# A change to a kernel

A Trainium2 kernel in Tile. Each change is traced through the code before it is run; then its result is given, and at the end why.

## The inputs

The reference program's inputs, by name, type and shape:

~~~text
L0_attn_x: float32 [4, 1024, 256]
L0_attn_W_xproj: float32 [130, 256]
L0_attn_dt_bias: float32 [2]
L0_attn_A_log: float32 [2]
L0_attn_D: float32 [2]
L0_ffn_w1: float32 [256, 1024]
L0_ffn_b1: float32 [1024]
L0_ffn_w2: float32 [1024, 256]
L0_ffn_b2: float32 [256]
L1_attn_Wqkv: float32 [256, 768]
L1_attn_bqkv: float32 [768]
L1_attn_Wout: float32 [256, 256]
L1_attn_bout: float32 [256]
L1_attn_omega: float32 [2, 16, 16, 32]
L1_attn_quad_nodes: float32 [2]
L1_attn_quad_weights: float32 [2]
L1_ffn_router_w: float32 [8, 256]
L1_ffn_expert_bias: float32 [8]
L1_ffn_w1: float32 [8, 512, 256]
L1_ffn_w3: float32 [8, 512, 256]
L1_ffn_w2: float32 [8, 256, 512]
L1_ffn_sw1: float32 [2, 512, 256]
L1_ffn_sw3: float32 [2, 512, 256]
L1_ffn_sw2: float32 [2, 256, 512]
~~~

## The kernel

This version passes the check below. Parts that the changes do not touch are left out, as marked.

~~~python
from contextlib import ExitStack
import numpy as np
import concourse.bass as bass
import concourse.tile as tile
from concourse import mybir
from concourse._compat import with_exitstack
from concourse.masks import make_identity, make_lower_triangular, make_upper_triangular
F32 = mybir.dt.float32
AF = mybir.ActivationFunctionType
ALU = mybir.AluOpType
AX = mybir.AxisListType
NO_SYNC = mybir.DependencyInfo(mybir.DependencyClass.NoSync, mybir.DependencyReason.DATA)
P = 128
NB, T, D = 4, 1024, 256
TB = 512
NT = TB // P
NBLK = NB * T // TB
KC = D // P
NST, NH1 = 64, 2
HID0 = 1024
NH, HD, NF = 16, 16, 64
NPR = NH // 2
V1 = HD + 1
NE, NSH, HID = 8, 2, 512
NTOK = NB * T
NSLOT = (2 * NTOK + NE * (P - 1)) // P
LN_EPS = 1e-5
CLIP_LO = float(np.exp(-20.0))
_VEC = {}
# ... lines 30 to 32 left out
]:
    _VEC[_name] = slice(_at, _at + _n)
    _at += _n
NVEC = _at
NCOL = HID0 // P + 2
PAIRS = [(0, 2), (1, 3), (4, 6), (5, 7)]
@with_exitstack
def two_layers(ctx: ExitStack, tc: tile.TileContext, x, vecs, cols, wx, w1, w2, wqkv, wout, obd, rw, moe, out):
    nc = tc.nc
    const = ctx.enter_context(tc.tile_pool(name="const", bufs=1))
    dram = ctx.enter_context(tc.tile_pool(name="dram", bufs=1, space=bass.MemoryType.DRAM))
    xp = ctx.enter_context(tc.tile_pool(name="xp", bufs=1))
    xtp = ctx.enter_context(tc.tile_pool(name="xtp", bufs=NBLK))
    sm = ctx.enter_context(tc.tile_pool(name="sm", bufs=2))
    psum = ctx.enter_context(tc.tile_pool(name="psum", bufs=8, space=bass.MemoryType.PSUM))
    def bank(name):
        return psum.tile([P, 512], F32, tag="bank", name=name)
    xv = x.rearrange("b (n c p) d -> (b n) p c d", c=NT, p=P)
    xs = [xp.tile([P, NT, D], F32, tag=f"x{i}", name=f"x{i}") for i in range(NBLK)]
    att_pool = tc.tile_pool(name="att", bufs=1)
    att = att_pool.__enter__()
    wx_sb = const.tile([P, KC, 2 + 2 * NST], F32, name="wx_sb")
    vec = const.tile([P, NVEC], F32, name="vec")
    col = const.tile([P, NCOL], F32, name="col")
    wqkv_sb = att.tile([P, KC, 3 * D], F32, name="wqkv_sb")
    wout_sb = att.tile([P, KC, D], F32, name="wout_sb")
    obd_sb = att.tile([P, NPR, P], F32, name="obd_sb")
    rw_sb = const.tile([P, KC, NE], F32, name="rw_sb")
    nc.sync.dma_start(out=xs[0], in_=xv[0])
    nc.sync.dma_start(out=wx_sb, in_=wx)
    nc.sync.dma_start(out=vec, in_=vecs.partition_broadcast(P))
    for i in range(1, NBLK):
        nc.sync.dma_start(out=xs[i], in_=xv[i])
    ident = const.tile([P, P], F32, name="ident")
    make_identity(nc, ident)
    mask_le = const.tile([P, P], F32, name="mask_le")
    make_upper_triangular(nc, mask_le)
    mask_gt = const.tile([P, P], F32, name="mask_gt")
    make_lower_triangular(nc, mask_gt, diag=False)
    ones = const.tile([P, P], F32, name="ones")
    nc.gpsimd.memset(ones, 1.0)
    mask_lt = const.tile([P, P], F32, name="mask_lt")
    make_upper_triangular(nc, mask_lt, diag=False)
    rev = const.tile([P, NE], F32, name="rev")
    for e in range(NE):
        nc.gpsimd.memset(rev[:, e : e + 1], float(NE - e))
    xg = dram.tile([NSLOT * P, D], F32, name="xg")
    yg = dram.tile([NSLOT * P, D], F32, name="yg")
    neg_a = const.tile([P, NH1], F32, name="neg_a")
    nc.scalar.activation(neg_a, vec[:, _VEC["A_log"]], AF.Exp)
    nc.vector.tensor_scalar_mul(neg_a, neg_a, -1.0)
    d_plus = const.tile([P, NH1], F32, name="d_plus")
    nc.vector.tensor_scalar_add(d_plus, vec[:, _VEC["D"]], 1.0)
    def rsqrt(v, shape, tag):
        s = sm.tile(shape, F32, tag=f"{tag}_s", name=f"{tag}_s")
        nc.scalar.activation(s, v, AF.Sqrt)
        r = sm.tile(shape, F32, tag=f"{tag}_r", name=f"{tag}_r")
        nc.vector.reciprocal(r, s)
        nc.vector.tensor_mul(r, r, v)
        nc.vector.tensor_add(s, s, r)
        nc.vector.tensor_scalar_mul(s, s, 0.5)
        nc.vector.reciprocal(r, s)
        return r
    def transposed(i):
        t = xtp.tile([P, KC, TB], F32, tag="xT", name=f"xT{i}")
        for c in range(KC):
            ps = bank(f"ps_t{i}_{c}")
            for j in range(NT):
                nc.tensor.transpose(ps[:, j * P : (j + 1) * P], xs[i][:, j, c * P : (c + 1) * P], ident)
            if c == 0:
                nc.vector.tensor_copy(t[:, c, :], ps)
            else:
                nc.scalar.copy(t[:, c, :], ps)
        return t
    def layernorm(i):
        st = sm.tile([P, NT, 6], F32, tag="ln_st", name=f"ln_st{i}")
        mv = sm.tile([P, NT, 2], F32, tag="ln_mv", name=f"ln_mv{i}")
        v = sm.tile([P, NT], F32, tag="ln_v", name=f"ln_v{i}")
        for j in range(NT):
            nc.vector.bn_stats(st[:, j, :], xs[i][:, j, :])
            nc.vector.bn_aggr(mv[:, j, :], st[:, j, :])
        nc.vector.tensor_scalar_add(v, mv[:, :, 1], LN_EPS)
        r = rsqrt(v, [P, NT], "ln")
        for j in range(NT):
            nc.vector.tensor_scalar(
                xs[i][:, j, :], xs[i][:, j, :], mv[:, j, 0:1], r[:, j : j + 1], ALU.subtract, ALU.mult
            )
    xT = [None] * NBLK
    def in_turns(steps):
        steps = list(steps)
        while steps:
            steps = [g for g in steps if next(g, g) is not g]
    def ssd_block(i, wk, states):
# ... lines 126 to 129 left out
        bcT = wk.tile([NST, 2, TB], F32, tag="bcT", name=f"bcT{i}", bufs=2)
# ... lines 131 to 141 left out
        ps = bank(f"ps_dtb{i}").rearrange("p (j n) -> p j n", j=NT)
# ... lines 143 to 151 left out
        dtb = wk.tile([P, NT, NH1 + NST], F32, tag="dtb", name=f"dtb{i}", bufs=2)
        nc.scalar.copy(dtb, ps[:, :, : NH1 + NST])
        yield
        def small(tag):
            return sm.tile([P, NT, NH1], F32, tag=f"ssd_{tag}", name=f"ssd_{tag}{i}")
        z, e, w, w2, q, dt, a = (small(t) for t in ("z", "e", "w", "w2", "q", "dt", "a"))
        bias = vec[:, _VEC["dt_bias"]].unsqueeze(1).to_broadcast([P, NT, NH1])
        nc.vector.tensor_add(z, dtb[:, :, :NH1], bias)
        nc.vector.scalar_tensor_tensor(e, z, -1.0, z, ALU.mult, ALU.max)
        nc.scalar.activation(e, e, AF.Exp, scale=-1.0)
        nc.vector.tensor_scalar_add(w, e, 2.0)
        nc.vector.reciprocal(w, w)
# ... lines 164 to 173 left out
        ps = bank(f"ps_cum{i}")
# ... lines 175 to 178 left out
        ex = sm.tile([P, 3, NT, NH1], F32, tag="ssd_ex", name=f"ssd_ex{i}")
# ... lines 180 to 183 left out
        for j in range(NT):
# ... lines 185 to 188 left out
            am = wk.tile([P, NH1, P], F32, tag="am", name=f"am{i}_{j}", bufs=4)
# ... lines 190 to 192 left out
            sc = wk.tile([P, P], F32, tag="sc", name=f"sc{i}_{j}", bufs=4)
            nc.vector.tensor_mul(sc, ps[:, :P], mask_le)
            dec = wk.tile([P, NH1, P], F32, tag="dec", name=f"dec{i}_{j}", bufs=4)
            nc.scalar.activation(dec.rearrange("p h l -> p (h l)"), ps[:, P : (1 + NH1) * P], AF.Exp)
            wt = wk.tile([P, NH1, P], F32, tag="wt", name=f"wt{i}_{j}", bufs=4)
# ... lines 198 to 211 left out
            if not last:
                ps_s = bank(f"ps_s{i}_{j}")
                bs = wk.tile([P, NH1, NST], F32, tag="bs", name=f"bs{i}_{j}", bufs=4)
# ... lines 215 to 223 left out
                new = wk.tile([NST, NH1, P], F32, tag="state", name=f"state{i}_{j}", bufs=4)
# ... lines 225 to 249 left out
        xT[i] = transposed(i)
    def ffn_block(i, wk, w1_sb, w2_sb):
        hT = wk.tile([P, HID0 // P, TB], F32, tag="hT", name=f"hT{i}", bufs=2)
        for m in range(HID0 // P):
            ps = bank(f"ps_h{i}_{m}")
            for k in range(KC):
                nc.tensor.matmul(
                    ps, w1_sb[:, k, m * P : (m + 1) * P], xT[i][:, k, :], start=(k == 0), stop=(k == KC - 1)
                )
            nc.scalar.activation(hT[:, m, :], ps, AF.Gelu, bias=col[:, m : m + 1])
        yield
        b2 = vec[:, _VEC["b2"]].unsqueeze(1).to_broadcast([P, NT, D])
        nc.gpsimd.tensor_add(xs[i], xs[i], b2)
        for jj in range(NT // 2):
            ps = bank(f"ps_f{i}_{jj}").rearrange("p (s d) -> p s d", s=2)
            for s in range(2):
                j = 2 * jj + s
                for m in range(HID0 // P):
                    nc.tensor.matmul(
                        ps[:, s, :],
                        hT[:, m, j * P : (j + 1) * P],
                        w2_sb[:, m, :],
                        start=(m == 0),
                        stop=(m == HID0 // P - 1),
                    )
            nc.vector.tensor_add(xs[i][:, 2 * jj : 2 * jj + 2, :], ps, xs[i][:, 2 * jj : 2 * jj + 2, :])
        yield
        layernorm(i)
        yield
        xT[i] = transposed(i)
    def attn_block(i, wk, kv, fscale, fcap, fbias, csq):
        qk = wk.tile([P, NT, 2 * D], F32, tag="qk", name=f"qk{i}", bufs=2)
        sq = wk.tile([P, NT, 2 * D], F32, tag="qkT", name=f"sq{i}", bufs=1)
        v1 = wk.tile([P, NT, NH * V1], F32, tag="v1", name=f"v1{i}", bufs=2)
        v1h = v1.rearrange("p j (h e) -> p j h e", e=V1)
        nc.gpsimd.memset(v1h[:, :, :, HD : HD + 1], 1.0)
        bq = vec[:, _VEC["bqkv"]]
        for j in range(NT):
            tok = slice(j * P, (j + 1) * P)
            ps = [bank(f"ps_qkv{i}_{j}_{s}") for s in range(2)]
            for s, c0, n in ((0, 0, 2 * D), (1, 2 * D, D)):
                for k in range(KC):
# ... lines 292 to 306 left out
        ss = sm.tile([P, NT * 2 * NH], F32, tag="ss", name=f"ss{i}")
# ... lines 308 to 313 left out
        qkT = wk.tile([P, 4, TB], F32, tag="qkT", name=f"qkT{i}", bufs=1)
# ... lines 315 to 324 left out
        for f in range(NPR):
            for s, fts in ((1, kf), (0, qf)):
                ps = bank(f"ps_p{i}_{f}_{s}")
                nc.tensor.matmul(ps, obd_sb[:, f, :], qkT[:, 2 * s + f // 4, :], start=True, stop=True)
                ft = wk.tile([P, TB], F32, tag="qkf", name=f"{'qk'[s]}f{i}_{f}", bufs=4 * NPR)
# ... lines 330 to 332 left out
                if s == 0:
                    nc.vector.tensor_scalar(ft, ft, CLIP_LO, csq, ALU.max, ALU.mult)
                else:
                    nc.vector.tensor_scalar_max(ft, ft, CLIP_LO)
        yield
        bout = vec[:, _VEC["bout"]].unsqueeze(1).to_broadcast([P, NT, D])
        nc.gpsimd.tensor_add(xs[i], xs[i], bout)
        for j in range(NT):
            tok = slice(j * P, (j + 1) * P)
            first, last = i % 2 == 0 and j == 0, i % 2 == 1 and j == NT - 1
            sc = []
            for g in range(2):
# ... lines 345 to 352 left out
                t = wk.tile([P, 8, P], F32, tag="sc", name=f"sc{i}_{j}_{g}", bufs=2)
# ... lines 354 to 377 left out
            if not last:
                kt = wk.tile([P, NPR, P], F32, tag="kt", name=f"kt{i}_{j}", bufs=1)
# ... lines 380 to 397 left out
            den = sm.tile([P, NH], F32, tag="den", name=f"den{i}_{j}")
            nc.vector.tensor_scalar_max(den.unsqueeze(2), oh[:, :, HD : HD + 1], 1e-6)
            nc.vector.reciprocal(den, den)
            o = wk.tile([P, D], F32, tag="o", name=f"o{i}_{j}", bufs=2)
# ... lines 402 to 407 left out
            oT = wk.tile([P, KC, P], F32, tag="oT", name=f"oT{i}_{j}", bufs=2)
# ... lines 409 to 412 left out
            nc.vector.tensor_add(xs[i][:, j, :], ps[:, :D], xs[i][:, j, :])
            yield
        layernorm(i)
        yield
        xT[i] = transposed(i)
    def router(i):
        shape = [P, NT, NE]
        at = slice(i * NT, (i + 1) * NT)
        def small(tag, width=NE):
            return sm.tile([P, NT, width], F32, tag=f"rt_{tag}", name=f"rt_{tag}{i}")
        ps = bank(f"ps_r{i}")[:, : NT * NE].rearrange("p (j e) -> p j e", e=NE)
        for j in range(NT):
            for k in range(KC):
                nc.tensor.matmul(
                    ps[:, j, :], xT[i][:, k, j * P : (j + 1) * P], rw_sb[:, k, :], start=(k == 0), stop=(k == KC - 1)
                )
        lg = small("lg")
        nc.vector.tensor_add(lg, ps, vec[:, _VEC["rb"]].unsqueeze(1).to_broadcast(shape))
        revb = rev.unsqueeze(1).to_broadcast(shape)
        tops = []
        for n in range(2):
            m, eq, pos = small(f"m{n}", 1), small(f"eq{n}"), small(f"pos{n}", 1)
            nc.vector.tensor_reduce(m, lg, AX.X, ALU.max)
            nc.vector.tensor_tensor(eq, lg, m.to_broadcast(shape), ALU.is_equal)
            nc.vector.tensor_mul(eq, eq, revb)
            nc.vector.tensor_reduce(pos, eq, AX.X, ALU.max)
            nc.vector.tensor_tensor(hot[:, n, at, :], eq, pos.to_broadcast(shape), ALU.is_equal)
            if n == 0:
                nc.vector.scalar_tensor_tensor(lg, hot[:, 0, at, :], -3.0e38, lg, ALU.mult, ALU.add)
            tops.append(m)
        e, r = small("e", 1), small("r", 1)
        nc.vector.tensor_sub(e, tops[1], tops[0])
        nc.scalar.activation(e, e, AF.Exp)
        nc.vector.tensor_scalar_add(r, e, 1.0)
        nc.vector.reciprocal(wgt[:, 0, at].unsqueeze(2), r)
        nc.vector.tensor_mul(wgt[:, 1, at].unsqueeze(2), e, wgt[:, 0, at].unsqueeze(2))
        sel = small("sel")
        nc.vector.tensor_add(sel, hot[:, 0, at, :], hot[:, 1, at, :])
        for j in range(NT):
            t = i * NT + j
            nc.vector.tensor_add(ahead[:, t + 1, :], ahead[:, t, :], sel[:, j, :])
        ps = bank(f"ps_pl{i}")[:, : NT * NE]
        nc.tensor.matmul(ps, mask_lt, sel.rearrange("p j e -> p (j e)"), start=True, stop=False)
        nc.tensor.matmul(ps, ones, ahead[:, at, :].rearrange("p j e -> p (j e)"), start=False, stop=True)
        nc.vector.tensor_copy(place[:, at, :].rearrange("p j e -> p (j e)"), ps)
    def dispatch(wk):
        ps = bank("ps_n")[:, :NE]
        nc.tensor.matmul(ps, ones, ahead[:, NTOK // P, :], start=True, stop=True)
        n_e = sm.tile([P, NE], F32, name="n_e")
        nc.vector.tensor_copy(n_e, ps)
        full = wk.tile([P, NE, NTOK // P], F32, name="full")
        nc.vector.tensor_tensor(full, n_e.unsqueeze(2).to_broadcast([P, NE, NTOK // P]), step128, ALU.is_gt)
        run = [sm.tile([P, 2 * NE], F32, name=f"run{n}") for n in range(2)]
        for r in run:
            nc.vector.memset(r, 0.0)
        nc.vector.tensor_reduce(run[0][:, NE + 1 :], full[:, : NE - 1, :], AX.X, ALU.add)
        for s, n in enumerate((1, 2, 4)):
            a, b = run[s % 2], run[(s + 1) % 2]
            nc.vector.tensor_add(b[:, NE:], a[:, NE:], a[:, NE - n : 2 * NE - n])
        first = run[1][:, NE:]
        after = wk.tile([1, NSLOT, NE - 1], F32, name="after")
        nc.vector.tensor_tensor(
            after, tile_no[:, :, 1:], first[:1, 1:].unsqueeze(1).to_broadcast([1, NSLOT, NE - 1]), ALU.is_ge
        )
        own = wk.tile([1, NSLOT], F32, name="own")
        nc.vector.tensor_reduce(own, after, AX.X, ALU.add)
        nc.vector.tensor_copy(whose, own)
        base = sm.tile([P, NE], F32, name="base")
        nc.vector.tensor_scalar_mul(base, first, float(P))
        shape = [P, NTOK // P, NE]
        at = wk.tile(shape, F32, name="at")
        nc.vector.tensor_add(at, place, base.unsqueeze(1).to_broadcast(shape))
        for n in range(2):
            mine = wk.tile(shape, F32, tag="mine", name=f"mine{n}", bufs=2)
            nc.vector.tensor_mul(mine, hot[:, n], at)
            sf = wk.tile([P, NTOK // P], F32, tag="sf", name=f"sf{n}", bufs=2)
            nc.vector.tensor_reduce(sf, mine, AX.X, ALU.add)
            nc.vector.tensor_copy(slot[:, n, :], sf)
        for i in range(NBLK):
            for j in range(NT):
                for n in range(2):
                    t = i * NT + j
                    ins = nc.gpsimd.indirect_dma_start(
                        out=xg,
                        out_offset=bass.IndirectOffsetOnAxis(ap=slot[:, n, t : t + 1], axis=0),
                        in_=xs[i][:, j, :],
                        in_offset=None,
                    )
                    tc.declare_no_dep(ins.ins, group="sent", reason="disjoint rows")
                    tc.add_to_no_dep_group("sent", ins.ins)
    def shared_block(i, n, w, wk):
        gT = wk.tile([P, HID // P, TB], F32, tag="gT", name=f"gT{n}_{i}", bufs=2)
        for m in range(HID // P):
            ps = [bank(f"ps_g{n}_{i}_{m}_{s}") for s in range(2)]
            for s in range(2):
                for k in range(KC):
                    nc.tensor.matmul(
                        ps[s],
                        w[:, 2 * s + k, m * P : (m + 1) * P],
                        xT[i][:, k, :],
                        start=(k == 0),
                        stop=(k == KC - 1),
                    )
            sl = wk.tile([P, TB], F32, tag="sl", name=f"sl{n}_{i}_{m}", bufs=3)
            nc.scalar.activation(sl, ps[0], AF.Silu)
            nc.vector.tensor_mul(gT[:, m, :], sl, ps[1])
        w2e = w[:, 4:6, :].rearrange("p a (b d) -> p (a b) d", d=D)
        for j in range(NT):
            ps = bank(f"ps_e{n}_{i}_{j}")
            for m in range(HID // P):
                nc.tensor.matmul(
                    ps[:, :D], gT[:, m, j * P : (j + 1) * P], w2e[:, m, :], start=(m == 0), stop=(m == HID // P - 1)
                )
            x_j = xs[i][:, j, :]
            nc.vector.tensor_add(x_j, ps[:, :D], x_j)
    def slot_tile(s, w13, w2, wk, ends):
        (load,), (e,) = nc.values_load_multi_w_load_instructions(
            whose[:1, s : s + 1], engines=[mybir.EngineType.PE], min_val=0, max_val=NE - 1
        )
        if len(ends) > 1:
            tc.add_manual_dep(load.ins, ends[-2].name, NO_SYNC, reason="few registers")
        xe = wk.tile([P, D], F32, tag="xe", name=f"xe{s}", bufs=4)
        nc.sync.dma_start(out=xe, in_=xg[s * P : (s + 1) * P, :])
        ps = bank(f"ps_xe{s}")
        for c in range(KC):
            nc.tensor.transpose(ps[:, c * P : (c + 1) * P], xe[:, c * P : (c + 1) * P], ident)
        xeT = wk.tile([P, KC, P], F32, tag="xeT", name=f"xeT{s}", bufs=3)
        nc.scalar.copy(xeT.rearrange("p c t -> p (c t)"), ps[:, :D])
        pg = [bank(f"ps_ge{s}_{a}") for a in range(2)]
        for a in range(2):
            for k in range(KC):
                nc.tensor.matmul(
                    pg[a],
                    xeT[:, k, :],
                    w13[:, bass.ds(e * (4 * HID) + (2 * a + k) * HID, HID)],
                    start=(k == 0),
                    stop=(k == KC - 1),
                )
        se = wk.tile([P, HID], F32, tag="se", name=f"se{s}", bufs=2)
        nc.scalar.activation(se, pg[0], AF.Silu)
        ge = wk.tile([P, HID], F32, tag="ge", name=f"ge{s}", bufs=2)
        nc.vector.tensor_mul(ge, se, pg[1])
        ps = bank(f"ps_gT{s}")
        for m in range(HID // P):
            nc.tensor.transpose(ps[:, m * P : (m + 1) * P], ge[:, m * P : (m + 1) * P], ident)
        geT = wk.tile([P, HID // P, P], F32, tag="geT", name=f"geT{s}", bufs=2)
        nc.vector.tensor_copy(geT.rearrange("p m t -> p (m t)"), ps)
        ps = bank(f"ps_ye{s}")
        for m in range(HID // P):
            mm = nc.tensor.matmul(
                ps[:, :D],
                geT[:, m, :],
                w2[:, bass.ds(e * (2 * HID) + m * D, D)],
                start=(m == 0),
                stop=(m == HID // P - 1),
            )
        ends.append(mm.ins)
        ye = wk.tile([P, D], F32, tag="ye", name=f"ye{s}", bufs=3)
        nc.scalar.copy(ye, ps[:, :D])
        nc.sync.dma_start(out=yg[s * P : (s + 1) * P, :], in_=ye)
    def combine_block(i, wk):
        for j in range(NT):
            t = i * NT + j
            for n in range(2):
                y = wk.tile([P, D], F32, tag="y", name=f"y{t}_{n}", bufs=8)
                nc.gpsimd.indirect_dma_start(
                    out=y,
                    out_offset=None,
                    in_=yg,
                    in_offset=bass.IndirectOffsetOnAxis(ap=slot[:, n, t : t + 1], axis=0),
                )
                x_j = xs[i][:, j, :]
                nc.vector.scalar_tensor_tensor(x_j, y, wgt[:, n, t : t + 1], x_j, ALU.mult, ALU.add)
        layernorm(i)
        nc.sync.dma_start(out=out.rearrange("b (n c p) d -> (b n) p c d", c=NT, p=P)[i], in_=xs[i])
    with tc.tile_pool(name="z", bufs=1) as wk:
        zero = wk.tile([P, 1024], F32, name="zero")
        nc.gpsimd.memset(zero, 0.0)
        rows = xg.rearrange("(p n) d -> p (n d)", p=P)
        for c in range(0, NSLOT * D, 1024):
            n = min(1024, NSLOT * D - c)
            nc.scalar.dma_start(out=rows[:, c : c + n], in_=zero[:, :n])
    with tc.tile_pool(name="l0", bufs=1) as wk:
        w1_sb = wk.tile([P, KC, HID0], F32, name="w1_sb")
        w2_sb = wk.tile([P, HID0 // P, D], F32, name="w2_sb")
        nc.sync.dma_start(out=col, in_=cols)
        nc.sync.dma_start(out=w1_sb, in_=w1)
        nc.sync.dma_start(out=w2_sb, in_=w2)
        nc.sync.dma_start(out=wqkv_sb, in_=wqkv)
        nc.sync.dma_start(out=obd_sb, in_=obd)
        nc.sync.dma_start(out=wout_sb, in_=wout)
        nc.sync.dma_start(out=rw_sb, in_=rw)
        states = [None] * NB
        for pair in PAIRS:
            in_turns(ssd_block(i, wk, states) for i in pair)
        for pair in PAIRS:
            in_turns(ffn_block(i, wk, w1_sb, w2_sb) for i in pair)
    with tc.tile_pool(name="l1a", bufs=1) as wk:
        node, weight = col[:, NCOL - 2 : NCOL - 1], col[:, NCOL - 1 : NCOL]
        fscale = const.tile([P, 1], F32, name="fscale")
        fcap = const.tile([P, 1], F32, name="fcap")
        fbias = const.tile([P, 1], F32, name="fbias")
        csq = const.tile([P, 1], F32, name="csq")
        v, s, r = (sm.tile([P, 1], F32, tag=f"nd_{t}", name=f"nd_{t}") for t in "vsr")
# ... lines 617 to 627 left out
        for pair in PAIRS:
            for i in pair:
                if i % 2 == 0:
                    kvs[i // 2] = wk.tile([P, NPR, 2 * V1], F32, tag="kv", name=f"kv{i}", bufs=2)
                    nc.gpsimd.memset(kvs[i // 2], 0.0)
            in_turns(attn_block(i, wk, kvs[i // 2], fscale, fcap, fbias, csq) for i in pair)
    att_pool.__exit__(None, None, None)
    rt = ctx.enter_context(tc.tile_pool(name="rt", bufs=1))
    step128 = rt.tile([P, NE, NTOK // P], F32, name="step128")
    nc.gpsimd.iota(
        step128, [[0, NE], [P, NTOK // P]], base=0, channel_multiplier=0, allow_small_or_imprecise_dtypes=True
    )
    tile_no = rt.tile([1, NSLOT, NE], F32, name="tile_no")
    nc.gpsimd.iota(
        tile_no, [[1, NSLOT], [0, NE]], base=0, channel_multiplier=0, allow_small_or_imprecise_dtypes=True
    )
    hot = rt.tile([P, 2, NTOK // P, NE], F32, name="hot")
    wgt = rt.tile([P, 2, NTOK // P], F32, name="wgt")
    ahead = rt.tile([P, NTOK // P + 1, NE], F32, name="ahead")
    nc.gpsimd.memset(ahead[:, 0, :], 0.0)
    place = rt.tile([P, NTOK // P, NE], F32, name="place")
    slot = rt.tile([P, 2, NTOK // P], mybir.dt.int32, name="slot")
    whose = rt.tile([1, NSLOT], mybir.dt.int32, name="whose")
    with tc.tile_pool(name="l1w", bufs=1) as wk:
        w13 = wk.tile([P, NE * 4 * HID], F32, name="w13")
        for e in range(NE):
            nc.sync.dma_start(
                out=w13[:, e * 4 * HID : (e + 1) * 4 * HID], in_=moe[NSH + e, :, :4, :].rearrange("p a h -> p (a h)")
            )
        with tc.tile_pool(name="l1s", bufs=1) as ws:
            for i in range(NBLK):
                router(i)
            dispatch(ws)
            for n in range(NSH):
                w = ws.tile([P, 6, HID], F32, tag="w", name=f"w{n}", bufs=1)
                nc.sync.dma_start(out=w, in_=moe[n])
                for i in range(NBLK):
                    shared_block(i, n, w, ws)
        with tc.tile_pool(name="l1e", bufs=1) as ws:
            w2e = ws.tile([P, NE * 2 * HID], F32, name="w2e")
            for e in range(NE):
                nc.sync.dma_start(
                    out=w2e[:, e * 2 * HID : (e + 1) * 2 * HID],
                    in_=moe[NSH + e, :, 4:, :].rearrange("p a h -> p (a h)"),
                )
            ends = []
            for s in range(NSLOT):
                slot_tile(s, w13, w2e, ws, ends)
        with tc.tile_pool(name="l1c", bufs=1) as ws:
            for i in range(NBLK):
                combine_block(i, ws)
def _rows(w):
    w = np.asarray(w)
    return w.reshape(-1, P, w.shape[-1]).transpose(1, 0, 2)
def _layout(g):
    omega = g["L1_attn_omega"]
    obd = np.zeros((P, NPR, P), omega.dtype)
# ... lines 685 to 687 left out
    nodes, weights = (np.tile(np.repeat(g[f"L1_attn_quad_{k}"], 32), 2)[:, None] for k in ("nodes", "weights"))
    def expert(w1, w3, w2):
        return np.concatenate([_rows(w1.T), _rows(w3.T), _rows(w2.T).reshape(P, 2, HID)], axis=1)
    f = {k: g[f"L1_ffn_{k}"] for k in ("w1", "w3", "w2", "sw1", "sw3", "sw2")}
    moe = [expert(f["sw1"][i], f["sw3"][i], f["sw2"][i]) for i in range(NSH)]
# ... lines 693 to 711 left out
def kernel(**inputs):
# ... lines 713 to 716 left out
    args = [
        nc.dram_tensor(f"in_{k}", a.shape, mybir.dt.from_np(a.dtype), kind="ExternalInput").ap()
        for k, a in arrays.items()
    ]
    out = nc.dram_tensor("out", (NB, T, D), F32, kind="ExternalOutput").ap()
# ... lines 722 to 726 left out
~~~

## The check

Each version is built for the chip and then run in the instruction-level simulator with its race detector on. The run must end, and the outputs must be finite and agree with the reference within bounds. A version can fail by a data race, a semaphore race, a deadlock, NaN or inf, wrong values, a read of memory that it has not written, or a refusal by the build. The simulator fills memory that was never written with NaN and refuses most reads of bytes that still belong to an earlier tile. Tile gives a tile its slot at its first write; tiles of one tag take their slots in the order in which the code first writes them, while other ready work may be reordered; a deadlock over slots is found when the kernel is built.

## Change 1, to the kernel above

~~~diff
--- before.py
+++ after.py
@@ -34,6 +34,9 @@
     _VEC[_name] = slice(_at, _at + _n)
     _at += _n
 NVEC = _at
+NVEC0 = _VEC["bqkv"].start
+def _later(name):
+    return slice(_VEC[name].start - NVEC0, _VEC[name].stop - NVEC0)
 NCOL = HID0 // P + 2
 PAIRS = [(0, 2), (1, 3), (4, 6), (5, 7)]
 @with_exitstack
@@ -42,7 +45,9 @@
     const = ctx.enter_context(tc.tile_pool(name="const", bufs=1))
     dram = ctx.enter_context(tc.tile_pool(name="dram", bufs=1, space=bass.MemoryType.DRAM))
     xp = ctx.enter_context(tc.tile_pool(name="xp", bufs=1))
-    xtp = ctx.enter_context(tc.tile_pool(name="xtp", bufs=NBLK))
+    xtp = ctx.enter_context(tc.tile_pool(name="xtp", bufs=NBLK // 2))
+    xtq_pool = tc.tile_pool(name="xtq", bufs=NBLK // 2, side="right")
+    xtq = xtq_pool.__enter__()
     sm = ctx.enter_context(tc.tile_pool(name="sm", bufs=2))
     psum = ctx.enter_context(tc.tile_pool(name="psum", bufs=8, space=bass.MemoryType.PSUM))
     def bank(name):
@@ -51,8 +56,11 @@
     xs = [xp.tile([P, NT, D], F32, tag=f"x{i}", name=f"x{i}") for i in range(NBLK)]
     att_pool = tc.tile_pool(name="att", bufs=1)
     att = att_pool.__enter__()
-    wx_sb = const.tile([P, KC, 2 + 2 * NST], F32, name="wx_sb")
-    vec = const.tile([P, NVEC], F32, name="vec")
+    l0_pool = tc.tile_pool(name="l0", bufs=1)
+    wk = l0_pool.__enter__()
+    wx_sb = wk.tile([P, KC, 2 + 2 * NST], F32, name="wx_sb")
+    vec0 = wk.tile([P, NVEC0], F32, name="vec0")
+    vec = const.tile([P, NVEC - NVEC0], F32, name="vec")
     col = const.tile([P, NCOL], F32, name="col")
     wqkv_sb = att.tile([P, KC, 3 * D], F32, name="wqkv_sb")
     wout_sb = att.tile([P, KC, D], F32, name="wout_sb")
@@ -60,7 +68,7 @@
     rw_sb = const.tile([P, KC, NE], F32, name="rw_sb")
     nc.sync.dma_start(out=xs[0], in_=xv[0])
     nc.sync.dma_start(out=wx_sb, in_=wx)
-    nc.sync.dma_start(out=vec, in_=vecs.partition_broadcast(P))
+    nc.sync.dma_start(out=vec0, in_=vecs[:NVEC0].partition_broadcast(P))
     for i in range(1, NBLK):
         nc.sync.dma_start(out=xs[i], in_=xv[i])
     ident = const.tile([P, P], F32, name="ident")
@@ -78,11 +86,17 @@
         nc.gpsimd.memset(rev[:, e : e + 1], float(NE - e))
     xg = dram.tile([NSLOT * P, D], F32, name="xg")
     yg = dram.tile([NSLOT * P, D], F32, name="yg")
+    hot = const.tile([P, 2, NTOK // P, NE], F32, name="hot")
+    wgt = const.tile([P, 2, NTOK // P], F32, name="wgt")
+    ahead = const.tile([P, NTOK // P + 1, NE], F32, name="ahead")
+    nc.gpsimd.memset(ahead[:, 0, :], 0.0)
+    slot = const.tile([P, 2, NTOK // P], mybir.dt.int32, name="slot")
+    whose = const.tile([1, NSLOT], mybir.dt.int32, name="whose")
     neg_a = const.tile([P, NH1], F32, name="neg_a")
-    nc.scalar.activation(neg_a, vec[:, _VEC["A_log"]], AF.Exp)
+    nc.scalar.activation(neg_a, vec0[:, _VEC["A_log"]], AF.Exp)
     nc.vector.tensor_scalar_mul(neg_a, neg_a, -1.0)
     d_plus = const.tile([P, NH1], F32, name="d_plus")
-    nc.vector.tensor_scalar_add(d_plus, vec[:, _VEC["D"]], 1.0)
+    nc.vector.tensor_scalar_add(d_plus, vec0[:, _VEC["D"]], 1.0)
     def rsqrt(v, shape, tag):
         s = sm.tile(shape, F32, tag=f"{tag}_s", name=f"{tag}_s")
         nc.scalar.activation(s, v, AF.Sqrt)
@@ -94,7 +108,7 @@
         nc.vector.reciprocal(r, s)
         return r
     def transposed(i):
-        t = xtp.tile([P, KC, TB], F32, tag="xT", name=f"xT{i}")
+        t = (xtq if i < NBLK // 2 else xtp).tile([P, KC, TB], F32, tag="xT", name=f"xT{i}")
         for c in range(KC):
             ps = bank(f"ps_t{i}_{c}")
             for j in range(NT):
@@ -155,7 +169,7 @@
         def small(tag):
             return sm.tile([P, NT, NH1], F32, tag=f"ssd_{tag}", name=f"ssd_{tag}{i}")
         z, e, w, w2, q, dt, a = (small(t) for t in ("z", "e", "w", "w2", "q", "dt", "a"))
-        bias = vec[:, _VEC["dt_bias"]].unsqueeze(1).to_broadcast([P, NT, NH1])
+        bias = vec0[:, _VEC["dt_bias"]].unsqueeze(1).to_broadcast([P, NT, NH1])
         nc.vector.tensor_add(z, dtb[:, :, :NH1], bias)
         nc.vector.scalar_tensor_tensor(e, z, -1.0, z, ALU.mult, ALU.max)
         nc.scalar.activation(e, e, AF.Exp, scale=-1.0)
@@ -258,7 +272,7 @@
                 )
             nc.scalar.activation(hT[:, m, :], ps, AF.Gelu, bias=col[:, m : m + 1])
         yield
-        b2 = vec[:, _VEC["b2"]].unsqueeze(1).to_broadcast([P, NT, D])
+        b2 = vec0[:, _VEC["b2"]].unsqueeze(1).to_broadcast([P, NT, D])
         nc.gpsimd.tensor_add(xs[i], xs[i], b2)
         for jj in range(NT // 2):
             ps = bank(f"ps_f{i}_{jj}").rearrange("p (s d) -> p s d", s=2)
@@ -283,7 +297,7 @@
         v1 = wk.tile([P, NT, NH * V1], F32, tag="v1", name=f"v1{i}", bufs=2)
         v1h = v1.rearrange("p j (h e) -> p j h e", e=V1)
         nc.gpsimd.memset(v1h[:, :, :, HD : HD + 1], 1.0)
-        bq = vec[:, _VEC["bqkv"]]
+        bq = vec[:, _later("bqkv")]
         for j in range(NT):
             tok = slice(j * P, (j + 1) * P)
             ps = [bank(f"ps_qkv{i}_{j}_{s}") for s in range(2)]
@@ -335,7 +349,7 @@
                 else:
                     nc.vector.tensor_scalar_max(ft, ft, CLIP_LO)
         yield
-        bout = vec[:, _VEC["bout"]].unsqueeze(1).to_broadcast([P, NT, D])
+        bout = vec[:, _later("bout")].unsqueeze(1).to_broadcast([P, NT, D])
         nc.gpsimd.tensor_add(xs[i], xs[i], bout)
         for j in range(NT):
             tok = slice(j * P, (j + 1) * P)
@@ -415,6 +429,8 @@
         layernorm(i)
         yield
         xT[i] = transposed(i)
+        yield
+        router(i)
     def router(i):
         shape = [P, NT, NE]
         at = slice(i * NT, (i + 1) * NT)
@@ -427,7 +443,7 @@
                     ps[:, j, :], xT[i][:, k, j * P : (j + 1) * P], rw_sb[:, k, :], start=(k == 0), stop=(k == KC - 1)
                 )
         lg = small("lg")
-        nc.vector.tensor_add(lg, ps, vec[:, _VEC["rb"]].unsqueeze(1).to_broadcast(shape))
+        nc.vector.tensor_add(lg, ps, vec[:, _later("rb")].unsqueeze(1).to_broadcast(shape))
         revb = rev.unsqueeze(1).to_broadcast(shape)
         tops = []
         for n in range(2):
@@ -448,20 +464,34 @@
         nc.vector.tensor_mul(wgt[:, 1, at].unsqueeze(2), e, wgt[:, 0, at].unsqueeze(2))
         sel = small("sel")
         nc.vector.tensor_add(sel, hot[:, 0, at, :], hot[:, 1, at, :])
+        order = [b for pair in PAIRS for b in pair] + [NBLK]
+        after = order[order.index(i) + 1] * NT
         for j in range(NT):
             t = i * NT + j
-            nc.vector.tensor_add(ahead[:, t + 1, :], ahead[:, t, :], sel[:, j, :])
-        ps = bank(f"ps_pl{i}")[:, : NT * NE]
-        nc.tensor.matmul(ps, mask_lt, sel.rearrange("p j e -> p (j e)"), start=True, stop=False)
-        nc.tensor.matmul(ps, ones, ahead[:, at, :].rearrange("p j e -> p (j e)"), start=False, stop=True)
-        nc.vector.tensor_copy(place[:, at, :].rearrange("p j e -> p (j e)"), ps)
+            to = t + 1 if j < NT - 1 else after
+            nc.vector.tensor_add(ahead[:, to, :], ahead[:, t, :], sel[:, j, :])
     def dispatch(wk):
+        step128 = wk.tile([P, NTOK // P], F32, name="step128")
+        nc.gpsimd.iota(
+            step128, [[P, NTOK // P]], base=0, channel_multiplier=0, allow_small_or_imprecise_dtypes=True
+        )
+        tile_no = wk.tile([1, NSLOT], F32, name="tile_no")
+        nc.gpsimd.iota(tile_no, [[1, NSLOT]], base=0, channel_multiplier=0, allow_small_or_imprecise_dtypes=True)
+        shape = [P, NTOK // P, NE]
+        sel = wk.tile(shape, F32, name="sel")
+        nc.vector.tensor_add(sel, hot[:, 0], hot[:, 1])
+        place = bank("ps_pl")[:, : NTOK // P * NE]
+        nc.tensor.matmul(place, ones, ahead[:, : NTOK // P, :].rearrange("p j e -> p (j e)"), start=True, stop=False)
+        nc.tensor.matmul(place, mask_lt, sel.rearrange("p j e -> p (j e)"), start=False, stop=True)
         ps = bank("ps_n")[:, :NE]
         nc.tensor.matmul(ps, ones, ahead[:, NTOK // P, :], start=True, stop=True)
         n_e = sm.tile([P, NE], F32, name="n_e")
         nc.vector.tensor_copy(n_e, ps)
         full = wk.tile([P, NE, NTOK // P], F32, name="full")
-        nc.vector.tensor_tensor(full, n_e.unsqueeze(2).to_broadcast([P, NE, NTOK // P]), step128, ALU.is_gt)
+        wide = [P, NE, NTOK // P]
+        nc.vector.tensor_tensor(
+            full, n_e.unsqueeze(2).to_broadcast(wide), step128.unsqueeze(1).to_broadcast(wide), ALU.is_gt
+        )
         run = [sm.tile([P, 2 * NE], F32, name=f"run{n}") for n in range(2)]
         for r in run:
             nc.vector.memset(r, 0.0)
@@ -472,16 +502,18 @@
         first = run[1][:, NE:]
         after = wk.tile([1, NSLOT, NE - 1], F32, name="after")
         nc.vector.tensor_tensor(
-            after, tile_no[:, :, 1:], first[:1, 1:].unsqueeze(1).to_broadcast([1, NSLOT, NE - 1]), ALU.is_ge
+            after,
+            tile_no.unsqueeze(2).to_broadcast([1, NSLOT, NE - 1]),
+            first[:1, 1:].unsqueeze(1).to_broadcast([1, NSLOT, NE - 1]),
+            ALU.is_ge,
         )
         own = wk.tile([1, NSLOT], F32, name="own")
         nc.vector.tensor_reduce(own, after, AX.X, ALU.add)
         nc.vector.tensor_copy(whose, own)
         base = sm.tile([P, NE], F32, name="base")
         nc.vector.tensor_scalar_mul(base, first, float(P))
-        shape = [P, NTOK // P, NE]
         at = wk.tile(shape, F32, name="at")
-        nc.vector.tensor_add(at, place, base.unsqueeze(1).to_broadcast(shape))
+        nc.vector.tensor_add(at, place.rearrange("p (t e) -> p t e", e=NE), base.unsqueeze(1).to_broadcast(shape))
         for n in range(2):
             mine = wk.tile(shape, F32, tag="mine", name=f"mine{n}", bufs=2)
             nc.vector.tensor_mul(mine, hot[:, n], at)
@@ -500,76 +532,101 @@
                     )
                     tc.declare_no_dep(ins.ins, group="sent", reason="disjoint rows")
                     tc.add_to_no_dep_group("sent", ins.ins)
-    def shared_block(i, n, w, wk):
-        gT = wk.tile([P, HID // P, TB], F32, tag="gT", name=f"gT{n}_{i}", bufs=2)
-        for m in range(HID // P):
-            ps = [bank(f"ps_g{n}_{i}_{m}_{s}") for s in range(2)]
-            for s in range(2):
+    def shared_blocks(jobs, wk):
+        def hidden(i, n, w):
+            gT = wk.tile([P, HID // P, TB], F32, tag="gT", name=f"gT{n}_{i}", bufs=2)
+            for m in range(HID // P):
+                ps = [bank(f"ps_g{n}_{i}_{m}_{s}") for s in range(2)]
+                for s in range(2):
+                    for k in range(KC):
+                        nc.tensor.matmul(
+                            ps[s],
+                            w[:, 2 * s + k, m * P : (m + 1) * P],
+                            xT[i][:, k, :],
+                            start=(k == 0),
+                            stop=(k == KC - 1),
+                        )
+                sl = wk.tile([P, TB], F32, tag="sl", name=f"sl{n}_{i}_{m}", bufs=2)
+                nc.scalar.activation(sl, ps[0], AF.Silu)
+                nc.vector.tensor_mul(gT[:, m, :], sl, ps[1])
+            return gT
+        def output(i, n, w, gT):
+            w2e = w[:, 4:6, :].rearrange("p a (b d) -> p (a b) d", d=D)
+            for jj in range(NT // 2):
+                ps = bank(f"ps_e{n}_{i}_{jj}").rearrange("p (s d) -> p s d", s=2)
+                for s in range(2):
+                    j = 2 * jj + s
+                    for m in range(HID // P):
+                        nc.tensor.matmul(
+                            ps[:, s, :],
+                            gT[:, m, j * P : (j + 1) * P],
+                            w2e[:, m, :],
+                            start=(m == 0),
+                            stop=(m == HID // P - 1),
+                        )
+                x_j = xs[i][:, 2 * jj : 2 * jj + 2, :]
+                nc.vector.tensor_add(x_j, ps, x_j)
+        due = None
+        for job in jobs:
+            gT = hidden(*job)
+            if due:
+                output(*due)
+            due = (*job, gT)
+        output(*due)
+    def slot_tiles(w13, w2, wk):
+        xeT, ge, geT, of = {}, {}, {}, {}
+        def turn(s):
+            xe = wk.tile([P, D], F32, tag="xe", name=f"xe{s}", bufs=4)
+            nc.sync.dma_start(out=xe, in_=xg[s * P : (s + 1) * P, :])
+            ps = bank(f"ps_xe{s}")
+            for c in range(KC):
+                nc.tensor.transpose(ps[:, c * P : (c + 1) * P], xe[:, c * P : (c + 1) * P], ident)
+            xeT[s] = wk.tile([P, KC, P], F32, tag="xeT", name=f"xeT{s}", bufs=2)
+            nc.scalar.copy(xeT[s].rearrange("p c t -> p (c t)"), ps[:, :D])
+        def hidden(s):
+            e = of[s] = nc.tensor.value_load(whose[:1, s : s + 1], min_val=0, max_val=NE - 1)
+            pg = [bank(f"ps_ge{s}_{a}") for a in range(2)]
+            for a in range(2):
                 for k in range(KC):
                     nc.tensor.matmul(
-                        ps[s],
-                        w[:, 2 * s + k, m * P : (m + 1) * P],
-                        xT[i][:, k, :],
+                        pg[a],
+                        xeT[s][:, k, :],
+                        w13[:, bass.ds(e * (4 * HID) + (2 * a + k) * HID, HID)],
                         start=(k == 0),
                         stop=(k == KC - 1),
                     )
-            sl = wk.tile([P, TB], F32, tag="sl", name=f"sl{n}_{i}_{m}", bufs=3)
-            nc.scalar.activation(sl, ps[0], AF.Silu)
-            nc.vector.tensor_mul(gT[:, m, :], sl, ps[1])
-        w2e = w[:, 4:6, :].rearrange("p a (b d) -> p (a b) d", d=D)
-        for j in range(NT):
-            ps = bank(f"ps_e{n}_{i}_{j}")
+            se = wk.tile([P, HID], F32, tag="se", name=f"se{s}", bufs=2)
+            nc.scalar.activation(se, pg[0], AF.Silu)
+            ge[s] = wk.tile([P, HID], F32, tag="ge", name=f"ge{s}", bufs=2)
+            nc.vector.tensor_mul(ge[s], se, pg[1])
+        def turn_hidden(s):
+            ps = bank(f"ps_gT{s}")
+            for m in range(HID // P):
+                nc.tensor.transpose(ps[:, m * P : (m + 1) * P], ge[s][:, m * P : (m + 1) * P], ident)
+            geT[s] = wk.tile([P, HID // P, P], F32, tag="geT", name=f"geT{s}", bufs=2)
+            nc.vector.tensor_copy(geT[s].rearrange("p m t -> p (m t)"), ps)
+        def output(s):
+            ps = bank(f"ps_ye{s}")
             for m in range(HID // P):
                 nc.tensor.matmul(
-                    ps[:, :D], gT[:, m, j * P : (j + 1) * P], w2e[:, m, :], start=(m == 0), stop=(m == HID // P - 1)
-                )
-            x_j = xs[i][:, j, :]
-            nc.vector.tensor_add(x_j, ps[:, :D], x_j)
-    def slot_tile(s, w13, w2, wk, ends):
-        (load,), (e,) = nc.values_load_multi_w_load_instructions(
-            whose[:1, s : s + 1], engines=[mybir.EngineType.PE], min_val=0, max_val=NE - 1
-        )
-        if len(ends) > 1:
-            tc.add_manual_dep(load.ins, ends[-2].name, NO_SYNC, reason="few registers")
-        xe = wk.tile([P, D], F32, tag="xe", name=f"xe{s}", bufs=4)
-        nc.sync.dma_start(out=xe, in_=xg[s * P : (s + 1) * P, :])
-        ps = bank(f"ps_xe{s}")
-        for c in range(KC):
-            nc.tensor.transpose(ps[:, c * P : (c + 1) * P], xe[:, c * P : (c + 1) * P], ident)
-        xeT = wk.tile([P, KC, P], F32, tag="xeT", name=f"xeT{s}", bufs=3)
-        nc.scalar.copy(xeT.rearrange("p c t -> p (c t)"), ps[:, :D])
-        pg = [bank(f"ps_ge{s}_{a}") for a in range(2)]
-        for a in range(2):
-            for k in range(KC):
-                nc.tensor.matmul(
-                    pg[a],
-                    xeT[:, k, :],
-                    w13[:, bass.ds(e * (4 * HID) + (2 * a + k) * HID, HID)],
-                    start=(k == 0),
-                    stop=(k == KC - 1),
-                )
-        se = wk.tile([P, HID], F32, tag="se", name=f"se{s}", bufs=2)
-        nc.scalar.activation(se, pg[0], AF.Silu)
-        ge = wk.tile([P, HID], F32, tag="ge", name=f"ge{s}", bufs=2)
-        nc.vector.tensor_mul(ge, se, pg[1])
-        ps = bank(f"ps_gT{s}")
-        for m in range(HID // P):
-            nc.tensor.transpose(ps[:, m * P : (m + 1) * P], ge[:, m * P : (m + 1) * P], ident)
-        geT = wk.tile([P, HID // P, P], F32, tag="geT", name=f"geT{s}", bufs=2)
-        nc.vector.tensor_copy(geT.rearrange("p m t -> p (m t)"), ps)
-        ps = bank(f"ps_ye{s}")
-        for m in range(HID // P):
-            mm = nc.tensor.matmul(
-                ps[:, :D],
-                geT[:, m, :],
-                w2[:, bass.ds(e * (2 * HID) + m * D, D)],
-                start=(m == 0),
-                stop=(m == HID // P - 1),
-            )
-        ends.append(mm.ins)
-        ye = wk.tile([P, D], F32, tag="ye", name=f"ye{s}", bufs=3)
-        nc.scalar.copy(ye, ps[:, :D])
-        nc.sync.dma_start(out=yg[s * P : (s + 1) * P, :], in_=ye)
+                    ps[:, :D],
+                    geT[s][:, m, :],
+                    w2[:, bass.ds(of[s] * (2 * HID) + m * D, D)],
+                    start=(m == 0),
+                    stop=(m == HID // P - 1),
+                )
+            ye = wk.tile([P, D], F32, tag="ye", name=f"ye{s}", bufs=2)
+            nc.scalar.copy(ye, ps[:, :D])
+            nc.sync.dma_start(out=yg[s * P : (s + 1) * P, :], in_=ye)
+        turn(0)
+        for s in range(NSLOT):
+            hidden(s)
+            if s > 0:
+                output(s - 1)
+            if s < NSLOT - 1:
+                turn(s + 1)
+            turn_hidden(s)
+        output(NSLOT - 1)
     def combine_block(i, wk):
         for j in range(NT):
             t = i * NT + j
@@ -585,28 +642,29 @@
                 nc.vector.scalar_tensor_tensor(x_j, y, wgt[:, n, t : t + 1], x_j, ALU.mult, ALU.add)
         layernorm(i)
         nc.sync.dma_start(out=out.rearrange("b (n c p) d -> (b n) p c d", c=NT, p=P)[i], in_=xs[i])
-    with tc.tile_pool(name="z", bufs=1) as wk:
-        zero = wk.tile([P, 1024], F32, name="zero")
-        nc.gpsimd.memset(zero, 0.0)
-        rows = xg.rearrange("(p n) d -> p (n d)", p=P)
-        for c in range(0, NSLOT * D, 1024):
-            n = min(1024, NSLOT * D - c)
-            nc.scalar.dma_start(out=rows[:, c : c + n], in_=zero[:, :n])
-    with tc.tile_pool(name="l0", bufs=1) as wk:
-        w1_sb = wk.tile([P, KC, HID0], F32, name="w1_sb")
-        w2_sb = wk.tile([P, HID0 // P, D], F32, name="w2_sb")
-        nc.sync.dma_start(out=col, in_=cols)
-        nc.sync.dma_start(out=w1_sb, in_=w1)
-        nc.sync.dma_start(out=w2_sb, in_=w2)
-        nc.sync.dma_start(out=wqkv_sb, in_=wqkv)
-        nc.sync.dma_start(out=obd_sb, in_=obd)
-        nc.sync.dma_start(out=wout_sb, in_=wout)
-        nc.sync.dma_start(out=rw_sb, in_=rw)
-        states = [None] * NB
-        for pair in PAIRS:
-            in_turns(ssd_block(i, wk, states) for i in pair)
-        for pair in PAIRS:
-            in_turns(ffn_block(i, wk, w1_sb, w2_sb) for i in pair)
+    w1_sb = wk.tile([P, KC, HID0], F32, name="w1_sb")
+    w2_sb = wk.tile([P, HID0 // P, D], F32, name="w2_sb")
+    nc.sync.dma_start(out=col, in_=cols)
+    nc.sync.dma_start(out=w1_sb, in_=w1)
+    nc.sync.dma_start(out=w2_sb, in_=w2)
+    nc.sync.dma_start(out=vec, in_=vecs[NVEC0:].partition_broadcast(P))
+    nc.sync.dma_start(out=wqkv_sb, in_=wqkv)
+    nc.sync.dma_start(out=obd_sb, in_=obd)
+    nc.sync.dma_start(out=wout_sb, in_=wout)
+    nc.sync.dma_start(out=rw_sb, in_=rw)
+    states = [None] * NB
+    for pair in PAIRS:
+        in_turns(ssd_block(i, wk, states) for i in pair)
+    for pair in PAIRS:
+        in_turns(ffn_block(i, wk, w1_sb, w2_sb) for i in pair)
+        if pair is PAIRS[0]:
+            zero = wk.tile([P, 1024], F32, name="zero")
+            nc.gpsimd.memset(zero, 0.0)
+            rows = xg.rearrange("(p n) d -> p (n d)", p=P)
+            for c in range(0, NSLOT * D, 1024):
+                n = min(1024, NSLOT * D - c)
+                tc.keep_in_program_order(nc.scalar.dma_start(out=rows[:, c : c + n], in_=zero[:, :n]))
+    l0_pool.__exit__(None, None, None)
     with tc.tile_pool(name="l1a", bufs=1) as wk:
         node, weight = col[:, NCOL - 2 : NCOL - 1], col[:, NCOL - 1 : NCOL]
         fscale = const.tile([P, 1], F32, name="fscale")
@@ -632,50 +690,37 @@
                     nc.gpsimd.memset(kvs[i // 2], 0.0)
             in_turns(attn_block(i, wk, kvs[i // 2], fscale, fcap, fbias, csq) for i in pair)
     att_pool.__exit__(None, None, None)
-    rt = ctx.enter_context(tc.tile_pool(name="rt", bufs=1))
-    step128 = rt.tile([P, NE, NTOK // P], F32, name="step128")
-    nc.gpsimd.iota(
-        step128, [[0, NE], [P, NTOK // P]], base=0, channel_multiplier=0, allow_small_or_imprecise_dtypes=True
-    )
-    tile_no = rt.tile([1, NSLOT, NE], F32, name="tile_no")
-    nc.gpsimd.iota(
-        tile_no, [[1, NSLOT], [0, NE]], base=0, channel_multiplier=0, allow_small_or_imprecise_dtypes=True
-    )
-    hot = rt.tile([P, 2, NTOK // P, NE], F32, name="hot")
-    wgt = rt.tile([P, 2, NTOK // P], F32, name="wgt")
-    ahead = rt.tile([P, NTOK // P + 1, NE], F32, name="ahead")
-    nc.gpsimd.memset(ahead[:, 0, :], 0.0)
-    place = rt.tile([P, NTOK // P, NE], F32, name="place")
-    slot = rt.tile([P, 2, NTOK // P], mybir.dt.int32, name="slot")
-    whose = rt.tile([1, NSLOT], mybir.dt.int32, name="whose")
+    half = NBLK // 2
     with tc.tile_pool(name="l1w", bufs=1) as wk:
         w13 = wk.tile([P, NE * 4 * HID], F32, name="w13")
-        for e in range(NE):
-            nc.sync.dma_start(
-                out=w13[:, e * 4 * HID : (e + 1) * 4 * HID], in_=moe[NSH + e, :, :4, :].rearrange("p a h -> p (a h)")
-            )
-        with tc.tile_pool(name="l1s", bufs=1) as ws:
-            for i in range(NBLK):
-                router(i)
+        def shared_weights(pool):
+            w = [pool.tile([P, 6, HID], F32, tag="w", name=f"w{n}", bufs=NSH) for n in range(NSH)]
+            for n in range(NSH):
+                nc.sync.dma_start(out=w[n], in_=moe[n])
+            return w
+        with tc.tile_pool(name="l1s", bufs=1) as ws, tc.manual_schedule(engines={mybir.EngineType.PE}):
+            w = shared_weights(ws)
+            for e in range(NE):
+                nc.sync.dma_start(
+                    out=w13[:, e * 4 * HID : (e + 1) * 4 * HID],
+                    in_=moe[NSH + e, :, :4, :].rearrange("p a h -> p (a h)"),
+                )
             dispatch(ws)
-            for n in range(NSH):
-                w = ws.tile([P, 6, HID], F32, tag="w", name=f"w{n}", bufs=1)
-                nc.sync.dma_start(out=w, in_=moe[n])
-                for i in range(NBLK):
-                    shared_block(i, n, w, ws)
-        with tc.tile_pool(name="l1e", bufs=1) as ws:
+            shared_blocks([(i, n, w[n]) for i in range(half) for n in range(NSH)], ws)
+        xtq_pool.__exit__(None, None, None)
+        with tc.tile_pool(name="l1e", bufs=1) as ws, tc.manual_schedule(engines={mybir.EngineType.PE}):
             w2e = ws.tile([P, NE * 2 * HID], F32, name="w2e")
             for e in range(NE):
                 nc.sync.dma_start(
                     out=w2e[:, e * 2 * HID : (e + 1) * 2 * HID],
                     in_=moe[NSH + e, :, 4:, :].rearrange("p a h -> p (a h)"),
                 )
-            ends = []
-            for s in range(NSLOT):
-                slot_tile(s, w13, w2e, ws, ends)
-        with tc.tile_pool(name="l1c", bufs=1) as ws:
-            for i in range(NBLK):
-                combine_block(i, ws)
+            slot_tiles(w13, w2e, ws)
+    with tc.tile_pool(name="l1c", bufs=1) as ws, tc.manual_schedule(engines={mybir.EngineType.PE}):
+        w = shared_weights(ws)
+        shared_blocks([(i, n, w[n]) for i in range(half, NBLK) for n in range(NSH)], ws)
+        for i in range(NBLK):
+            combine_block(i, ws)
 def _rows(w):
     w = np.asarray(w)
     return w.reshape(-1, P, w.shape[-1]).transpose(1, 0, 2)
~~~

### Trace

**Step 1. The hunks in order.**
- `NVEC0`, `_later`: split index of the vector table.
- `xtp` gets 4 slots; new `xtq`, 4 slots, `side="right"`.
- `l0_pool` is opened early; `wx_sb` and new `vec0` live in it; `vec` holds only the tail.
- `hot`, `wgt`, `ahead`, `slot`, `whose` move to `const`.
- `transposed` chooses `xtq` for i < 4.
- Bias reads are renamed to `vec0` or `_later`.
- `attn_block` yields once more, then calls `router(i)`.
- `router`: `ahead` is chained through `order`; the `place` matmuls leave.
- `dispatch`: smaller `step128` and `tile_no`, new `sel`, `place` in one PSUM bank.
- `shared_blocks`: hidden part one job ahead of the output; `sl` 2 slots; two outputs per bank.
- `slot_tiles`: software pipeline; `xeT` 2, `ye` 2; `value_load` on PE.
- Zero fill of `xg` moves after the first ffn pair, from a tile in `l0`.
- Tail: weights in two slots, `xtq_pool` closed after blocks 0 to 3, second half in `l1c`, `manual_schedule` on PE.

**Step 2. The vector split.** `vec0` is written by `vecs[:NVEC0].partition_broadcast(P)`, and `vec` by `vecs[NVEC0:]`. Does every reader find its bytes? `A_log`, `D`, `dt_bias`, `b2` go to `vec0` with the old index, and `bqkv`, `bout`, `rb` subtract `NVEC0`. The order of the table stands in left-out lines 30 to 32, so it cannot be confirmed. The names follow layer order, and the split begins at `bqkv`, the first name of layer 1. Both DMAs are traced before their readers. `vec0` is last read by `ffn_block`, before `l0_pool.__exit__`. `wx_sb` has its readers in unprinted `ssd_block` lines, which also belong to layer 0.

**Step 3. Pool nesting.** On the left stand const, xp, xtp, sm, att, l0. `l0` closes, l1a opens and closes, then att closes: last in, first out. Does closing `xtq` while `l1w` is open break the order? It was opened on the other side, where it stands alone, so the left stack is undisturbed. Its tiles are xT0 to xT3. The last readers are the jobs `for i in range(half)`, traced just before `xtq_pool.__exit__`. Blocks 4 to 7 use `xtp`, which `ctx` holds to the end.

**Step 4. Are four xT slots enough for each half?** First round allocations in `xtq` are 0, 2, 1, 3. In ffn, pair (0, 2) reads xT0 and xT2 for `hT` before `transposed(0)` asks for a slot; the old xT0 is then releasable. Then xT2 follows, later 1 and 3. The attention round does the same after the qkv matmuls, whose printed loop precedes the transposes. The pair (4, 6) uses the other pool. At most four live values per pool, so no slot cycle arises.

**Step 5. The `ahead` chain.** `order` is [0, 2, 1, 3, 4, 6, 5, 7, 8].
- router(0): t = 0, 1, 2 write 1, 2, 3; t = 3 writes `after` = 8.
- router(2): reads 8, writes 9, 10, 11; t = 11 writes 4.
- router(1): reads 4, writes 5, 6, 7; t = 7 writes 12.
- router(3): ends at 16; router(4): ends at 24; router(6): reads 24, ends at 20; router(5): ends at 28; router(7): t = 31 writes 32.

Is a read traced before its write? `in_turns` advances the lower block first in every round, and both partners show the same yields in the printed lines, so router(0) precedes router(2). Entry 0 comes from the memset. All 33 entries are written once, and entry 32 holds the total. Ranks now follow this block order rather than token order, but they remain a bijection, and the gather uses the same `slot` as the scatter. The answer per token is unchanged.

**Step 6. `dispatch` arithmetic.** `place` is `bank("ps_pl")[:, :256]`, 1024 bytes in one 2 KiB bank. The first matmul has `start=True` and covers all 256 columns; the second adds `mask_lt` times `sel`. The order of the two terms is swapped against the old code, and the sum is the same. Small integers stay exact. `ps_n` has its own bank, so its start does not clear these bits. The Trainium skill's PSUM page confines a clear to the bank and quadrants written. The Vector add that forms `at` has one PSUM input and one SBUF input, which is legal. `full` compares n_e[e] with 128t; `after` compares tile number with first[e] for e = 1..7, shape [1, 71, 7]. Both are the old comparisons with broadcasts, and both inputs start at partition 0.

**Step 7. Router in the attention scope.** `lg`, `eq`, `m` and the others have two slots in `sm`, and each call ends its use before the call two later. `rw_sb` and `rev` are written long before. `ps_r` is one bank with closed groups. Nothing is read unwritten.

**Step 8. Shared experts with PE in program order.** Job 0 writes gT slot 0, job 1 slot 1, then output(0) frees slot 0, then job 2 writes it. For a middle job k, gT k-2 has been consumed by output(k-2), which precedes hidden(k). The last output is issued after the loop. Each `ps_e` bank holds columns 0..255 and 256..511; the group for s = 0 is complete before s = 1 starts, and `first_mm` clears bits, not data. The Vector add reads both afterwards. Scatters read `xs` before these adds by tracing order, and do not wait on PE, so banks drain.

**Step 9. `slot_tiles`.** PE order is turn 0; hidden 0; turn 1; turn_hidden 0; hidden 1; output 0; turn 2; turn_hidden 1. At turn 2, xeT0 was consumed by hidden 0, so two slots suffice. output(s-1) reads geT[s-1] before turn_hidden(s) writes geT[s]. At s = 70 no turn follows, and output(70) closes the loop. Five banks per trip out of eight, each drained by ACT or Vector work that needs nothing later on PE. `of[s]` lives across hidden(s+1): about two loaded values at once, and PE program order holds that bound where the old manual dependency did. All 71 tiles of `yg` are written before gathers.

**Step 10. Zero fill.** Columns 71 * 256 = 18176 go in 18 pieces, the last 768 wide. `zero` is memset first. The scatters' no-dependency group contains only scatters, so the order against the fill remains tracked. ACT may issue these DMAs. `xg` is complete in coverage as before.

**Step 11. Space.** In l1s: w13 65536, w 24576, gT 16384, sl 4096, dispatch near 8 KiB, xs and xT 65536, const near 11 KiB, the printed tags of sm about 4 KiB: about 199 KiB under 208. l1e shrinks with `xtq` gone. In l1a the printed tiles are 117376, att 12288, xs and xT 65536, totalling 195200; const is near 10.8 KB and the printed tags of sm near 4.2 KB, about 210200 against about 212,800. Growth over the passing code is about 3900 in tables less 1040 for `wx_sb` and roughly 1 KB for `vec0`, under 2 KB. Unprinted `attn_block` lines might hold further tags, so this total cannot be closed fully.

**Step 12. Weighing.** No certain fault was met. The riskiest new access is router(2) reading `ahead[:, 8, :]`, closed by `to = t + 1 if j < NT - 1 else after` together with the turn order. What remains open is the l1a space, the table order and the builder calls `side`, `manual_schedule` and `keep_in_program_order`. A pass is expected, with a build refusal the nearest alternative.

Verdict before the run: it passes the check (chance of passing: 77 in 100).

### Result

The version passed the check. It also gave the right result on a Trainium2 chip.

## Why change 1 passed

A near version read memory that it had not written, or went out of bounds:

~~~text
RuntimeError: Attempt to read data for sbuf tensor ahead_140 (id: 30) accessed memory that's uninitialized
~~~

From that version to this one:

~~~diff
--- before.py
+++ after.py
@@ -465,7 +465,10 @@
         sel = small("sel")
         nc.vector.tensor_add(sel, hot[:, 0, at, :], hot[:, 1, at, :])
+        order = [b for pair in PAIRS for b in pair] + [NBLK]
+        after = order[order.index(i) + 1] * NT
         for j in range(NT):
             t = i * NT + j
-            nc.vector.tensor_add(ahead[:, t + 1, :], ahead[:, t, :], sel[:, j, :])
+            to = t + 1 if j < NT - 1 else after
+            nc.vector.tensor_add(ahead[:, to, :], ahead[:, t, :], sel[:, j, :])
     def dispatch(wk):
         step128 = wk.tile([P, NTOK // P], F32, name="step128")
~~~

`attn_block` now ends in `router(i)`, so routers run in the order of `PAIRS`: 0, 2, 1, 3, 4, 6, 5, 7. The running count in `ahead` crosses from block to block, and that is where it could most easily break. `router(2)` comes second and starts by reading `ahead[:, 8, :]`. With `order` and `after`, `router(0)` ends by writing entry 8, since the next block is 2 and `after` is 2 * 4. Block 2 then ends in entry 4 for block 1, block 1 in 12, block 3 in 16, and so on to entry 32, which `dispatch` reads as the total.

The near version wrote `ahead[:, t + 1, :]` always. There `router(0)` filled only entries 1 to 4, and entry 8 would come from `router(1)` at t = 7, which is traced after `router(2)`. The message names `ahead_140` as uninitialized, and the hunk changes only the target of that add. The read of entry 8 is likely the one refused, since the message gives no index. The rule, that a version can fail by a read of memory that it has not written, comes from the check. Slots follow block order instead of token order, but scatter and gather share `slot`, so results stand.

The trace in hindsight. Step 5 decided it: it walked all eight routers and found each start entry written first.
Step 8 is false at "do not wait on PE": scatters need `slot`, hence `place` and `ps_n`, both PE matmuls. They precede the shared matmuls, so no cycle follows.
Step 11 is false at "about 199 KiB": the listed terms give about 195. Its l1a sum, 195200, recounts correctly.
Steps 2, 5 and 11 rested partly on left-out lines: the table order, the yields of `attn_block`, and any further tags. The pass settles that l1a fits, that the build accepts `side`, `manual_schedule` and `keep_in_program_order`, and, with right values, the vector split.

To carry over. When a per-block step carrying a running total moves into a loop with another block order, list that order and check that each block's starting entry is written by the block run just before it.
